# A change to a kernel

A Trainium2 kernel in raw Bass. Each change is traced through the code before it is run; then its result is given, and at the end why.

## The inputs

From the reference program:

~~~python
kernel_name = 'mk_xattn_ffn_d1_seqx_r4_0d354f'
~~~

The reference program's inputs, by name, type and shape:

~~~text
x: float32 [4, 512, 256]
ctx_1024: float32 [4, 512, 256]
mask_Bx1x1xS2_ff0: float32 [4, 1, 1, 512]
L0_xattn_W_Q: float32 [16, 256, 64]
L0_xattn_W_K: float32 [16, 256, 64]
L0_xattn_W_V: float32 [16, 256, 64]
L0_xattn_W_O: float32 [16, 64, 256]
L0_xattn_b_Q: float32 [16, 64]
L0_xattn_b_K: float32 [16, 64]
L0_xattn_b_V: float32 [16, 64]
L0_xattn_b_O: float32 [256]
L0_ffn_shared_w1: float32 [512, 256]
L0_ffn_shared_w2: float32 [256, 512]
L0_ffn_expert_w1: float32 [8, 512, 256]
L0_ffn_expert_w2: float32 [8, 256, 512]
L0_ffn_router_w: float32 [8, 256]
L0_ffn_ln_gamma: float32 [256]
L0_ffn_ln_beta: float32 [256]
~~~

## The kernel

This version passes the check below. Parts that the changes do not touch are left out, as marked.

~~~python
from contextlib import ExitStack
import concourse.bass as bass
from concourse import mybir
F32 = mybir.dt.float32
F32R = mybir.dt.float32r
U32 = mybir.dt.uint32
I32 = mybir.dt.int32
ALU = mybir.AluOpType
ACT = mybir.ActivationFunctionType
AX = mybir.AxisListType
P = 128
B, S, D = 4, 512, 256
T = B * S
NT = T // P
KT = D // P
H, DH = 16, 64
HP = H // 2
QT = S // P
F = 512
FT = F // P
NE = 8
EPS = 1e-5
# ... lines 23 to 28 left out
S_ALL = P * QT * (QT + 1) // 2
T_UNITS = [[0], [1, 3], [2]]
T_W = [S - P * j for j in range(QT)]
T_OFF = {0: 0, 1: T_W[0], 3: T_W[0] + T_W[1], 2: T_W[0] + T_W[1] + T_W[3]}
def wait_alone(eng, s, value, passed):
    eng.wait_ge(s, value)
    eng.sem_inc(passed, 1)
def attention(nc, ap, zt):
    with ExitStack() as ctx:
        def sb(name, shape, dt=F32):
            return ctx.enter_context(nc.sbuf_tensor(name, shape, dt))
# ... lines 40 to 44 left out
def attention_seen_keys(nc, x, ctx_t, mask, wkqv, bkq_d, ident_d, zt, xh, xl, lowest, future):
    ctx = ExitStack()
    with ctx:
        def sb(name, shape, dt=F32):
            return ctx.enter_context(nc.sbuf_tensor(name, shape, dt))
        def sem(name):
            return ctx.enter_context(nc.semaphore(name))
# ... lines 52 to 54 left out
        ident = sb("ident", [P, P])
# ... lines 56 to 60 left out
        stats = sb("stats", [P, 2, QT, 6])
        mv = sb("mv", [P, 2, QT, 2])
        var_eps = sb("var_eps", [P, 2, QT])
        neg_half = sb("neg_half", [P, QT])
        rstd = sb("rstd", [P, 2, QT])
# ... lines 66 to 72 left out
        NSB = 4
        sc = sb("sc", [P, NSB, S_ALL])
        mx = sb("mx", [P, NSB, QT])
# ... lines 76 to 83 left out
        pps = ctx.enter_context(nc.psum_tensor("pps", [P, 2, 512], F32))
        SB_ = [(0, 0), (0, P), (1, 0), (2, 0)]
# ... lines 86 to 89 left out
        s_zero, s_gp, s_tab, passed = sem("s_zero"), sem("s_gp"), sem("s_tab"), sem("passed")
# ... lines 91 to 98 left out
        C = {s_wkq: 16, s_wv: 16, s_skq: 3, s_sv: 2, s_proj: 3 * B, s_hi: 4 * B, s_lo: 4 * B,
# ... lines 100 to 102 left out
        def at(turn, s, k):
            return turn * C[s] + (C[s] + k)
# ... lines 105 to 108 left out
        def split(index, last=False):
# ... lines 110 to 112 left out
        def projected(index, last=False):
# ... lines 114 to 124 left out
        def schedule(eng, step):
            for k in range(-5, 0):
                step(0, k, False)
            with eng.Fori(0, HP - 1) as hp:
                for k in range(NH):
                    step(hp, k, False)
            for k in range(NH):
                step(HP - 1, k, True)
# ... lines 133 to 152 left out
            def turn(hp, last):
                if not last:
                    sp.wait_ge(s_skq, at(hp, s_skq, C[s_skq]))
                    sp.dma_start(wraw[:, 0:2], wkqv[hp + 1, :, 0:2]).then_inc(s_wkq, 16)
                    sp.wait_ge(s_sv, at(hp, s_sv, C[s_sv]))
                    sp.dma_start(wraw[:, 2], wkqv[hp + 1, :, 2]).then_inc(s_wv, 16)
                for u in range(B):
                    sp.wait_ge(s_za, at(hp, s_za, 2 * u + 2))
                    sp.dma_start(zt[hp, :, u * S:(u + 1) * S], zz[:, u % 2]).then_inc(s_zo[u % 2], 16)
# ... lines 162 to 167 left out
        def _(pool):
# ... lines 169 to 179 left out
            def power(b):
                pool.wait_ge(s_ve, b + 1)
                pool.tensor_tensor(rstd[:, b % 2], var_eps[:, b % 2], neg_half[:], ALU.pow).then_inc(s_rstd, 1)
# ... lines 183 to 216 left out
            def step(turn, k, last_turn):
                if head(k + 2, last_turn):
                    n = k + 2
                    wait_alone(pool, s_rc, at(turn, s_rc, n + 1), passed)
                    for i in range(QT):
                        e = sc[:, n % NSB, S_OFF[i]:S_OFF[i] + S_W[i]]
                        pool.tensor_tensor(e, e, rc[:, n % NSB, i:i + 1].to_broadcast([P, S_W[i]]), ALU.mult).then_inc(s_nrm, 1)
                if not last_turn:
                    if k == 1:
                        split_kq(turn, 1)
                    if k == 4:
                        split_v(turn, 1)
            schedule(pool, step)
        @block.tensor
        def _(pe):
# ... lines 232 to 243 left out
            def project(turn, which, u, last_turn, between=None):
# ... lines 245 to 270 left out
            def scores(turn, n):
# ... lines 272 to 274 left out
                for i in range(QT):
                    bank, col = SB_[i]
# ... lines 277 to 286 left out
            def turn_probs(turn, n, units):
                if 0 in units:
                    pe.wait_ge(s_nrm, at(turn, s_nrm, 4 * n + 4))
                for m in units:
                    tiles = T_UNITS[m]
# ... lines 292 to 311 left out
            def step(turn, k, last_turn):
# ... lines 313 to 330 left out
        def _(act):
# ... lines 332 to 347 left out
            def high(turn, which, u, last_turn):
                n = unit(which, u)
                act.wait_ge(s_proj, at(turn, s_proj, projected(n, last_turn)))
                src = pps[:, n % 2, :]
# ... lines 352 to 354 left out
                elif which == Q_:
                    for s in range(2):
                        rows = slice(s * DH, (s + 1) * DH)
# ... lines 358 to 376 left out
            def z_copy(turn, n):
                u, s = n // 2, n % 2
                rows = slice(s * DH, (s + 1) * DH)
# ... lines 380 to 383 left out
            def step(turn, k, last_turn):
                if k >= 0:
                    probs_high(turn, k)
                if head(k + 2, last_turn):
                    exps(turn, k + 2)
                for which, u in step_projections(k, last_turn):
                    high(turn, which, u, last_turn)
                if k >= 0:
                    z_copy(turn, k)
            schedule(act, step)
        @block.vector
        def _(dve):
# ... lines 396 to 435 left out
            def low(turn, which, u, last_turn):
                n = unit(which, u)
                src = pps[:, n % 2, :]
# ... lines 439 to 442 left out
                elif which == Q_:
                    for s in range(2):
                        rows = slice(s * DH, (s + 1) * DH)
# ... lines 446 to 459 left out
            def masked_max(turn, n):
# ... lines 461 to 463 left out
                for i in range(QT):
                    bank, col = SB_[i]
# ... lines 466 to 470 left out
            def negate_max(turn, n):
# ... lines 472 to 475 left out
                dve.tensor_tensor(lowest[:, u], lowest[:, u], mx[:, n % NSB, :], ALU.min).then_inc(s_low, 1)
            def reciprocal(turn, n):
                dve.wait_ge(s_exp, at(turn, s_exp, 4 * n + 4))
                dve.reciprocal(rc[:, n % NSB, :], rs[:, n % NSB, :]).then_inc(s_rc, 1)
            def probs_low(turn, n, m):
# ... lines 481 to 483 left out
                dve.tensor_tensor(pl[:, n % 2, o:o + w], tps[:, g % 2, 0:w], ph[:, n % 2, o:o + w].bitcast(F32),
                                  ALU.subtract).then_inc(s_pl, 1)
            def z_add(turn, n):
                u, s = n // 2, n % 2
                rows = slice(s * DH, (s + 1) * DH)
                dve.wait_ge(s_zc, at(turn, s_zc, n + 1))
                dve.tensor_tensor(zz[rows, u % 2, :], zps[DH:P, :], zz[rows, u % 2, :], ALU.add).then_inc(s_za, 1)
            def step(turn, k, last_turn):
# ... lines 492 to 512 left out
def attention_all_keys(nc, ap, zt, xh, xl, lowest, future):
    ctx = ExitStack()
    with ctx:
        def sb(name, shape, dt=F32):
            return ctx.enter_context(nc.sbuf_tensor(name, shape, dt))
        def sem(name):
            return ctx.enter_context(nc.semaphore(name))
        ident, ones = sb("ident_a", [P, P]), sb("ones_a", [P, P])
# ... lines 521 to 531 left out
        sc = sb("sc_a", [P, S])
        mx, nm, rs, rc = (sb(n, [P, 1]) for n in ("mx_a", "nm_a", "rs_a", "rc_a"))
        pt = sb("pt", [P, QT, P])
        zz = sb("zz_a", [P, S])
        pps = ctx.enter_context(nc.psum_tensor("pps_a", [P, 3, S], F32))
# ... lines 537 to 541 left out
        a_in, a_gp, a_near, a_count, a_again, passed = (sem(n) for n in (
            "a_in", "a_gp", "a_near", "a_count", "a_again", "a_passed"))
        a_ld, a_kqv, a_copy, a_vt, a_sc, a_vec, a_nm, a_exp, a_p, a_pt, a_ptc, a_z, a_out = (sem(n) for n in (
            "a_ld", "a_kqv", "a_copy", "a_vt", "a_sc", "a_vec", "a_nm", "a_exp", "a_p", "a_pt", "a_ptc", "a_z", "a_out"))
        UNITS = [(s, i) for s in range(2) for i in range(QT)]
        C = {a_ld: 48, a_kqv: 1, a_copy: 3, a_vt: 1, a_sc: 8, a_vec: 63, a_nm: 8, a_exp: 8, a_p: 8, a_pt: 8, a_ptc: 8,
             a_z: 8, a_out: 16}
        block = ctx.enter_context(nc.Block())
        def loops(eng, turn):
            eng.wait_ge(a_again, 1)
# ... lines 552 to 557 left out
        def _(sp):
            sp.dma_start(ident[:], ap["ident"]).then_inc(a_in, 16)
            sp.dma_start(bias[:], ap["bkq"]).then_inc(a_in, 16)
            def turn(hp, b, at):
                sp.wait_ge(a_out, at(a_out, 0))
                sp.dma_start(w[:], ap["wkqv"][hp]).then_inc(a_ld, 16)
                sp.dma_start(mask[:], ap["mask"][b]).then_inc(a_ld, 16)
                sp.dma_start(c[:], ap["ctx_t"].rearrange("p k (b n) -> b p k n", b=B)[b]).then_inc(a_ld, 16)
                sp.wait_ge(a_z, at(a_z, 8))
                sp.wait_ge(a_vec, at(a_vec, C[a_vec]))
                sp.dma_start(zt.rearrange("h p (b n) -> h b p n", b=B)[hp, b], zz[:]).then_inc(a_out, 16)
# ... lines 569 to 581 left out
        def _(pe):
# ... lines 583 to 585 left out
            def turn(hp, b, at):
# ... lines 587 to 598 left out
                for g, (s, i) in enumerate(UNITS):
                    rows = slice(s * DH, (s + 1) * DH)
                    pe.wait_ge(a_z, at(a_z, g))
                    pe.matmul(sps[:], kqv[rows, 1, i * P:(i + 1) * P], kqv[rows, 0, :], start=True, stop=True).then_inc(a_sc, 1)
# ... lines 603 to 612 left out
        def _(act):
            def turn(hp, b, at):
                for g in range(len(UNITS)):
                    act.wait_ge(a_nm, at(a_nm, g + 1))
                    act.activation(sc[:], sc[:], ACT.Exp, bias=nm[:], scale=SCALE, accum_out=rs[:]).then_inc(a_exp, 1)
            loops(act, turn)
        @block.vector
        def _(dve):
            dve.memset(ones[:], 1.0).then_inc(a_near, 1)
            dve.scalar_tensor_tensor(out=near[:], in0=lowest[:], scalar=-W8 * FAR_BELOW, in1=future[:],
                                     op0=ALU.add, op1=ALU.is_lt).then_inc(a_near, 1)
            dve.wait_ge(a_near, 2)
            dve.tensor_reduce(nears[:], near[:].rearrange("p b i -> p (b i)"), AX.X, ALU.add).then_inc(a_near, 1)
# ... lines 626 to 631 left out
            def turn(hp, b, at):
                done = [0]
                def link(ins):
                    done[0] += 1
                    ins.then_inc(a_vec, 1)
                    dve.wait_ge(a_vec, at(a_vec, done[0]))
# ... lines 638 to 642 left out
                for which in (0, 1):
                    dve.tensor_scalar(kqv[:, which, :], pps[:, which, :], bias[:, bass.ds(hp, 1), which], None, ALU.add).then_inc(a_copy, 1)
# ... lines 645 to 647 left out
                for g, (s, i) in enumerate(UNITS):
# ... lines 649 to 658 left out
                    dve.tensor_scalar(nm[:], mx[:], -SCALE, None, ALU.mult).then_inc(a_nm, 1)
                    dve.wait_ge(a_exp, at(a_exp, g + 1))
                    link(dve.reciprocal(rc[:], rs[:]))
                    dve.tensor_scalar(sc[:], sc[:], rc[:], None, ALU.mult).then_inc(a_p, 1)
                    dve.wait_ge(a_pt, at(a_pt, g + 1))
                    dve.tensor_copy(pt[:], tps[:]).then_inc(a_ptc, 1)
                    dve.wait_ge(a_z, at(a_z, g + 1))
                    link(dve.tensor_copy(zz[s * DH:(s + 1) * DH, diag], zps[s * DH:(s + 1) * DH, :]))
                assert done[0] == C[a_vec], done
# ... lines 668 to 673 stand in the diff
            return ctx.enter_context(nc.sbuf_tensor(name, shape, dt))
        keep = {
            "x2": sb("x2", [P, NT, D]),
            "h": sb("h", [P, NT, D]),
            "slot": sb("slot", [P, NT], U32),
            "prob": sb("prob", [P, NT]),
            "expert": sb("expert", [P, NA], I32),
            "ident": sb("ident2", [P, P]),
            "t1": sb("t1", [P, NE + 1, KT, F], F32R),
            "t2": sb("t2", [P, NE + 1, FT, D], F32R),
            "s1": sb("s1", [P, NE + 1, F]),
            "s2": sb("s2", [P, NE + 1, D]),
# ... lines 686 to 688 left out
def route(nc, ap, zt, rows_in, x2, h, slot, prob, expert, ident, t1, t2, s1, s2):
    ctx = ExitStack()
    with ctx:
        def sb(name, shape, dt=F32):
            return ctx.enter_context(nc.sbuf_tensor(name, shape, dt))
        def sem(name):
            return ctx.enter_context(nc.semaphore(name))
        wo = sb("wo", [P, HP, D])
# ... lines 697 to 709 stand in the diff
        rstd = sb("rstd2", [P, QT])
        neg_half = sb("neg_half2", [P, QT])
        numbers = sb("numbers", [P, NA])
        before = sb("before", [P, P])
# ... lines 714 to 719 left out
        ends = sb("ends", [P, 2, NE])
        first = sb("first", [P, NE])
        pos = sb("pos", [P, NT, NE])
        fslot = sb("fslot", [P, NT])
# ... lines 724 to 775 stand in the diff
                pool.sem_inc(s, c)
            pool.memset(zero[:], 0.0).then_inc(r_gp, 1)
            pool.memset(neg_half[:], -0.5).then_inc(r_gp, 1)
            pool.memset(ones[:], 1.0).then_inc(r_gp, 1)
            pool.iota(numbers[:], pattern=[[1, NA]], base=0, channel_multiplier=0,
                      allow_small_or_imprecise_dtypes=True).then_inc(r_gp, 1)
            pool.wait_ge(r_gp, 4)
            pool.affine_select(out=before[:], in_=ones[:], compare_op=ALU.is_gt, fill=0.0, base=0,
# ... lines 784 to 794 stand in the diff
                pool.tensor_tensor(hb, hb, rows[:, 1:2, :].to_broadcast([P, QT, D]), ALU.mult).then_inc(r_hg, 1)
                pool.wait_ge(r_hx, at(b, r_hx, 0))
# ... lines 797 to 837 stand in the diff
            pe.wait_ge(r_bv, 1)
# ... lines 839 to 850 stand in the diff
                pe.wait_ge(r_add, at(b, r_add, 4 * k + 4))
                pe.matmul(wps[:, 0, :], ones[:], wsum[:, k % 2, 0:F], start=True, stop=True)
                pe.matmul(wps[:, 1, 0:D], ones[:], wsum[:, k % 2, F:], start=True, stop=True).then_inc(r_sum, 1)
            def logits(b):
                pe.wait_ge(r_h, at(b, r_h, 1))
                pe.wait_ge(r_hc, at(b, r_hc, 0))
                for kt in range(KT):
                    for t in range(QT):
                        last = pe.transpose(hps[:, kt, t * P:(t + 1) * P], hx[:, t, kt * P:(kt + 1) * P], ident[:])
                last.then_inc(r_ht, 1)
                pe.wait_ge(r_hc, at(b, r_hc, 1))
                pe.wait_ge(r_e, at(b, r_e, 0))
                for t in range(QT):
# ... lines 864 to 877 stand in the diff
            pe.matmul(cps[:, 0], before[:], hot[:], start=True, stop=True)
# ... lines 879 to 959 stand in the diff
                    done[0] += 1
                    ins.then_inc(r_link, 1)
                    dve.wait_ge(r_link, at(b, r_link, done[0]))
                def wide(v):
                    return v.rearrange("p (t o) -> p t o", o=1).to_broadcast([P, QT, NE])
                m, e, below, cand = (small[:, n] for n in range(4))
# ... lines 966 to 973 stand in the diff
                link(dve.reciprocal(pr, es))
                link(dve.tensor_tensor(prob[:].rearrange("p (b t) -> p b t", b=B)[:, b], pr, em, ALU.mult))
                link(dve.tensor_tensor(below, e, wide(em), ALU.is_lt))
                link(dve.scalar_tensor_tensor(out=cand, in0=below, scalar=float(NE), in1=iota, op0=ALU.mult, op1=ALU.add))
# ... lines 978 to 990 stand in the diff
            def link(ins):
                done[0] += 1
                ins.then_inc(r_tail, 1)
                dve.wait_ge(r_tail, done[0])
            rank, total = cps[:, 0], cps[:, 1]
            link(dve.tensor_copy(count[:, 0], total))
            src, dst = 0, 1
            for k in (1, 2, 4, 8):
                link(dve.tensor_copy(count[:, dst, 0:k], count[:, src, 0:k]))
                link(dve.tensor_tensor(count[:, dst, k:], count[:, src, k:], count[:, src, 0:NT - k], ALU.add))
                src, dst = dst, src
# ... lines 1002 to 1013 left out
            link(dve.tensor_tensor(first[:], ends[:, a], first[:], ALU.subtract))
            link(dve.tensor_tensor(pos[:], count[:, src], total, ALU.subtract))
            link(dve.tensor_tensor(pos[:], pos[:], rank, ALU.add))
            link(dve.scalar_tensor_tensor(out=pos[:], in0=first[:].rearrange("p (o n) -> p o n", o=1).to_broadcast([P, NT, NE]),
# ... lines 1018 to 1030 stand in the diff
    with ctx:
        def sb(name, shape, dt=F32):
            return ctx.enter_context(nc.sbuf_tensor(name, shape, dt))
        def ps(name):
            return ctx.enter_context(nc.psum_tensor(name, [P, 2, 512], F32))
        def sem(name):
            return ctx.enter_context(nc.semaphore(name))
        hb = sb("hb", [P, 2, D])
        hh, hl = sb("hh", [P, 2, KT, P], F32R), sb("hl", [P, 2, KT, P], F32R)
        zf = sb("zf", [P, 2, F])
# ... lines 1041 to 1059 stand in the diff
            if not isinstance(j, int) or 2 * j + m >= 0:
                eng.wait_ge(s, j * 2 + (m + 1))
        def after_dma(eng, s, n):
            j, m = n
            if not isinstance(j, int) or 2 * j + m >= 0:
                eng.wait_ge(s[m % 2], j * 16 + 16 * (m // 2 + 1))
        def there(n):
            j, m = n
            return not isinstance(j, int) or 0 <= 2 * j + m < NA
        def number(n):
            return n[0] * 2 + n[1]
        def schedule(eng, step):
            def at(m):
                return lambda k: (0, m + k)
            for m in LEAD:
                step(at(m))
            with eng.Fori(0, BODY) as j:
                for m in (LEAD.stop, LEAD.stop + 1):
                    step(lambda k, m=m: (j, m + k))
            for m in (NA - 2, NA - 1, NA):
                step(at(m))
        block = ctx.enter_context(nc.Block())
        @block.sync
        def _(sp):
# ... lines 1084 to 1089 stand in the diff
                step(lambda k, m=m: (0, m + k))
# ... lines 1091 to 1121 stand in the diff
                return pe.value_load(expert[0:1, bass.ds(number(n), 1)], min_val=0, max_val=NE)
            def step(i):
                n = i(2)
                if there(n):
# ... lines 1126 to 1151 left out
                if there(n):
# ... lines 1153 to 1157 left out
                    for v, j in parts:
                        last = pe.matmul(yps[:, k, 0:D], v[:, k, j, :], t2[:, bass.ds(e, 1), j, :].rearrange("p o n -> p (o n)"),
                                         start=((v, j) == parts[0]), stop=((v, j) == parts[-1]))
                    last.then_inc(f_y, 1)
            schedule(pe, step)
# ... lines 1163 to 1168 stand in the diff
                    after(act, f_ht, n)
                    after(act, f_f, i(0))
                    act.activation(hh[:, k].rearrange("p t n -> p (t n)"), hps[:, k, 0:D], ACT.Copy).then_inc(f_hh, 1)
                n = i(0)
# ... lines 1173 to 1176 left out
                    act.activation(gh[:, k].rearrange("p t n -> p (t n)"), gps[:, k, :], ACT.Copy).then_inc(f_gh, 1)
                n = i(1)
                if there(n):
                    k = n[1] % 2
# ... lines 1181 to 1187 stand in the diff
                return dve.value_load(expert[0:1, bass.ds(number(n), 1)], min_val=0, max_val=NE)
            def step(i):
                n = i(2)
                if there(n):
                    k = n[1] % 2
                    after(dve, f_hh, n)
                    dve.tensor_tensor(hl[:, k].rearrange("p t n -> p (t n)"), hps[:, k, 0:D],
                                      hh[:, k].bitcast(F32).rearrange("p t n -> p (t n)"), ALU.subtract).then_inc(f_hl, 1)
                n = i(1)
                if there(n):
# ... lines 1198 to 1201 left out
                    dve.tensor_tensor(zf[:, k], fps[:, k, :], s1[:, bass.ds(e, 1), :].rearrange("p o n -> p (o n)"), ALU.mult).then_inc(f_z, 1)
                n = i(0)
                if there(n):
                    k = n[1] % 2
                    after(dve, f_gh, n)
                    dve.tensor_tensor(gl[:, k].rearrange("p t n -> p (t n)"), gps[:, k, :],
                                      gh[:, k].bitcast(F32).rearrange("p t n -> p (t n)"), ALU.subtract).then_inc(f_gl, 1)
                n = i(-1)
                if there(n):
                    k = n[1] % 2
                    e = block_expert(n)
                    after(dve, f_y, n)
# ... lines 1214 to 1225 stand in the diff
    import concourse.bacc as _bacc
    from concourse import mybir as _mybir
    from concourse.bass_utils import run_bass_kernel_spmd as _run
    a = {k: _np.asarray(v) for k, v in inputs.items()}
# ... lines 1230 to 1254 left out
    rows_in, rows_out = (nc.dram_tensor(n, (NA * P, D), _mybir.dt.float32, kind="Internal").ap() for n in ("rows_in", "rows_out"))
# ... lines 1256 to 1258 left out
~~~

## The check

Each version is built for the chip and then run in the instruction-level simulator with its race detector on. The run must end, and the outputs must be finite and agree with the reference within bounds. A version can fail by a data race, a semaphore race, a deadlock, NaN or inf, wrong values, a read of memory that it has not written, or a refusal by the build. The simulator fills memory that was never written with NaN and refuses most reads of bytes that still belong to an earlier tile.

## Change 1, to the kernel above

~~~diff
--- before.py
+++ after.py
@@ -668,6 +668,7 @@
             loops(dve, turn)
 NB = NT + NE - 1
 NA = NT + NB
+NS = NT // 2
 def feed_forward(nc, ap, zt, rows_in, rows_out, out):
     with ExitStack() as ctx:
         def sb(name, shape, dt=F32):
@@ -697,13 +698,14 @@
         rows = sb("rows", [P, 3, D])
         wr = sb("wr", [P, KT, NE])
         bv = sb("bv", [P, HP])
-        bvw = sb("bvw", [P, HP, P])
         zs = sb("zs", [P, 2, HP, P])
         hx = sb("hx", [P, QT, D])
         hs = sb("hs", [P, KT, S])
-        ww = sb("ww", [P, 2, KT * F + FT * D])
-        wa = sb("wa", [P, 2, KT * F + FT * D])
+        bvw = hs[:].rearrange("p k (g n) -> p (k g) n", n=P)
+        ww = sb("ww", [P, 3, KT * F + FT * D])
+        wa = sb("wa", [P, KT * F + FT * D])
         wsum = sb("wsum", [P, 2, F + D])
+        over = sb("over", [P, F + D])
         stats = sb("stats2", [P, QT, 6])
         mv = sb("mv2", [P, QT, 2])
         ve = sb("ve2", [P, QT])
@@ -724,52 +726,65 @@
         ended = sb("ended", [P, NB, NE])
         fexp = sb("fexp", [P, NB])
         zero = sb("zero", [P, D])
-        ops = ctx.enter_context(nc.psum_tensor("ops", [P, 2, 512], F32))
+        NO = 3
+        ops = ctx.enter_context(nc.psum_tensor("ops", [P, NO, 512], F32))
         hps = ctx.enter_context(nc.psum_tensor("hps", [P, 2, 512], F32))
         wps = ctx.enter_context(nc.psum_tensor("wps", [P, 2, 512], F32))
-        rps = ctx.enter_context(nc.psum_tensor("rps", [P, QT, NE], F32))
-        cps = ctx.enter_context(nc.psum_tensor("cps", [P, 2, NT, NE], F32))
+        last_ps = ctx.enter_context(nc.psum_tensor("last_ps", [P, 512], F32))
+        rps = last_ps[:, 0:QT * NE].rearrange("p (t e) -> p t e", t=QT)
+        cps = last_ps[:, 256:512].rearrange("p (a t e) -> p a t e", a=2, t=NT)
         r_in, r_gp, r_x, r_bv, r_bo, r_xb, passed, r_fill = (sem(n) for n in (
             "r_in", "r_gp", "r_x", "r_bv", "r_bo", "r_xb", "r_passed", "r_fill"))
         r_z = [sem("r_z0"), sem("r_z1")]
-        r_w = [sem(f"r_w{k}") for k in range(2)]
-        r_abs, r_sgn, r_add, r_sum, r_size, r_big, r_t = (sem(n) for n in (
-            "r_abs", "r_sgn", "r_add", "r_sum", "r_size", "r_big", "r_t"))
+        r_w = [sem(f"r_w{k}") for k in range(3)]
+        r_abs, r_add, r_sum, r_size, r_over, r_div, r_round, r_t = (sem(n) for n in (
+            "r_abs", "r_add", "r_sum", "r_size", "r_over", "r_div", "r_round", "r_t"))
         r_o, r_res, r_dve, r_link, r_ve, r_pow, r_n2, r_hg, r_h, r_ht, r_hc, r_log, r_e, r_ez = (sem(n) for n in (
             "r_o", "r_res", "r_dve", "r_link", "r_ve", "r_pow", "r_n2", "r_hg", "r_h", "r_ht", "r_hc", "r_log", "r_e", "r_ez"))
-        r_hot, r_cnt, r_tail, r_rows, r_sct, r_hx = sem("r_hot"), sem("r_cnt"), sem("r_tail"), sem("r_rows"), sem("r_sct"), sem("r_hx")
-        NNORM, NSOFT = 5 * QT, 8
-        C = {r_z[0]: 32, r_z[1]: 32, r_o: QT, r_res: QT, r_dve: NNORM, r_link: NSOFT, r_ve: 2, r_pow: 2, r_n2: 1, r_hg: 1,
+        r_hot, r_cnt, r_tail, r_rows, r_hx = sem("r_hot"), sem("r_cnt"), sem("r_tail"), sem("r_rows"), sem("r_hx")
+        NNORM, NSOFT = 2 * QT, 8
+        C = {r_z[0]: 32, r_z[1]: 32, r_o: QT, r_xb: 1, r_res: QT, r_dve: NNORM, r_link: NSOFT, r_ve: 1, r_pow: 1, r_n2: 1, r_hg: 1,
              r_h: 1, r_ht: 1, r_hc: 1, r_hx: 1, r_log: 1, r_e: 1, r_ez: 1,
-             r_w[0]: 32, r_w[1]: 16, r_abs: 3, r_sgn: 3, r_add: 12, r_sum: 3, r_size: 6, r_big: 6, r_t: 6}
+             r_w[0]: 16, r_w[1]: 16, r_w[2]: 16, r_abs: 3, r_add: 12, r_sum: 3, r_size: 6, r_over: 6, r_div: 6, r_round: 3, r_t: 3}
         WK = 3
         TURNS = (NE + 1) // WK
         assert TURNS * WK == NE + 1 and TURNS == B - 1
         W1 = KT * F
         def at(turn, s, k):
             return turn * C[s] + (C[s] + k)
-        def wait_reuse(eng, turn, k):
-            eng.wait_ge(r_t, at(turn, r_t, (0, -2, 2)[k]))
+        def bank(t):
+            return t % NO
+        def turns(eng, turn):
+            with eng.Fori(0, TURNS - 1) as b:
+                turn(b, True)
+            turn(TURNS - 1, False)
         block = ctx.enter_context(nc.Block())
         @block.sync
         def _(sp):
-            for d, s in ((ident, "ident"), (wo, "wo"), (rows, "rows"), (wr, "wr"), (bv, "bv")):
+            for d, s in ((wo, "wo"), (bv, "bv"), (rows, "rows"), (ident, "ident"), (wr, "wr")):
                 sp.dma_start(d[:], ap[s]).then_inc(r_in, 16)
             sp.dma_start(x2[:], ap["x"].rearrange("(t p) d -> p t d", p=P)).then_inc(r_x, 16)
-            def heads_out(b):
+            def heads_out(b, tiles=range(QT)):
                 zv = zt.rearrange("h p (b t q) -> b t p h q", b=B, q=P)
-                for t in range(QT):
+                for t in tiles:
                     sp.wait_ge(r_o, at(b, r_o, t - 1))
                     sp.dma_start(zs[:, t % 2], zv[b, t]).then_inc(r_z[t % 2], 16)
-            heads_out(0)
+            def weights(b):
+                for k in range(WK):
+                    sp.wait_ge(r_t, at(b, r_t, k - 2))
+                    sp.dma_start(ww[:, k], ap["w"][b * WK + k]).then_inc(r_w[k], 16)
+            def turn(b, more):
+                heads_out(b + 1)
+                if more:
+                    weights(b + 1)
+            heads_out(0, (0, 1))
+            weights(0)
+            heads_out(0, (2, 3))
             sp.wait_ge(r_gp, 1)
-            sp.dma_start(rows_in[T:].rearrange("(n p) d -> p n d", p=P),
+            sp.dma_start(rows_in[NS * P:(NS + NB) * P].rearrange("(n p) d -> p n d", p=P),
                          zero[:].rearrange("p (o d) -> p o d", o=1).to_broadcast([P, NB, D])).then_inc(r_fill, 16)
-            with sp.Fori(0, B - 1) as b:
-                for k in range(WK):
-                    wait_reuse(sp, b, k)
-                    sp.dma_start(ww[:, k % 2], ap["w"][b * WK + k]).then_inc(r_w[k % 2], 16)
-                heads_out(b + 1)
+            turns(sp, turn)
+            sp.wait_ge(r_fill, 16)
         @block.gpsimd
         def _(pool):
             for s, c in C.items():
@@ -784,11 +799,12 @@
                                pattern=[[1, P]], channel_multiplier=-1).then_inc(r_gp, 1)
             pool.wait_ge(r_x, 16)
             pool.wait_ge(r_bv, 2)
-            pool.tensor_tensor(x2[:], x2[:], rows[:, 0:1, :].to_broadcast([P, NT, D]), ALU.add).then_inc(r_xb, 1)
-            def powers(b):
-                for k in range(2):
-                    pool.wait_ge(r_ve, at(b, r_ve, k + 1))
-                    pool.tensor_tensor(rstd[:], ve[:], neg_half[:], ALU.pow).then_inc(r_pow, 1)
+            def add_bias(b):
+                xb = x2[:].rearrange("p (b t) d -> p b t d", b=B)[:, b]
+                pool.tensor_tensor(xb, xb, rows[:, 0:1, :].to_broadcast([P, QT, D]), ALU.add).then_inc(r_xb, 1)
+            def power(b):
+                pool.wait_ge(r_ve, at(b, r_ve, 1))
+                pool.tensor_tensor(rstd[:], ve[:], neg_half[:], ALU.pow).then_inc(r_pow, 1)
             def scale_shift(b):
                 hb = h[:].rearrange("p (b t) d -> p b t d", b=B)[:, b]
                 wait_alone(pool, r_n2, at(b, r_n2, 1), passed)
@@ -797,41 +813,31 @@
                 wait_alone(pool, r_hg, at(b, r_hg, 1), passed)
                 pool.tensor_tensor(hx[:], hb, rows[:, 2:3, :].to_broadcast([P, QT, D]), ALU.add).then_inc(r_h, 1)
             def size_sums(b, k):
-                a1 = wa[:, k % 2, 0:W1].rearrange("p (t n) -> p t n", t=KT)
-                a2 = wa[:, k % 2, W1:].rearrange("p (t n) -> p t n", t=FT)
-                pool.wait_ge(r_sum, at(b, r_sum, k - 1 if k != 1 else -1))
+                a1 = wa[:, 0:W1].rearrange("p (t n) -> p t n", t=KT)
+                a2 = wa[:, W1:].rearrange("p (t n) -> p t n", t=FT)
+                pool.wait_ge(r_sum, at(b, r_sum, (0, -1, 1)[k]))
                 wait_alone(pool, r_abs, at(b, r_abs, k + 1), passed)
                 pool.tensor_tensor(wsum[:, k % 2, 0:F], a1[:, 0], a1[:, 1], ALU.add).then_inc(r_add, 1)
                 pool.tensor_tensor(wsum[:, k % 2, F:], a2[:, 0], a2[:, 1], ALU.add).then_inc(r_add, 1)
                 for j in range(2, FT):
                     wait_alone(pool, r_add, at(b, r_add, 4 * k + j), passed)
                     pool.tensor_tensor(wsum[:, k % 2, F:], wsum[:, k % 2, F:], a2[:, j], ALU.add).then_inc(r_add, 1)
-            def ternary(b, k):
-                pool.wait_ge(r_sgn, at(b, r_sgn, k + 1))
-                wait_alone(pool, r_big, at(b, r_big, 2 * k + 2), passed)
-                e = b * WK + k
-                pool.tensor_tensor(t1[:, bass.ds(e, 1)].rearrange("p o t n -> p (o t n)"), wa[:, k % 2, 0:W1], ww[:, k % 2, 0:W1],
-                                   ALU.mult).then_inc(r_t, 1)
-                pool.tensor_tensor(t2[:, bass.ds(e, 1)].rearrange("p o t n -> p (o t n)"), wa[:, k % 2, W1:], ww[:, k % 2, W1:],
-                                   ALU.mult).then_inc(r_t, 1)
-            powers(0)
+            def turn(b, more):
+                add_bias(b + 1)
+                if more:
+                    for k in range(WK - 1):
+                        size_sums(b + 1, k)
+                power(b + 1)
+                scale_shift(b + 1)
+                if more:
+                    size_sums(b + 1, WK - 1)
+            add_bias(0)
+            for k in range(WK - 1):
+                size_sums(0, k)
+            power(0)
             scale_shift(0)
-            with pool.Fori(0, B - 1) as b:
-                size_sums(b, 0)
-                size_sums(b, 1)
-                ternary(b, 0)
-                size_sums(b, 2)
-                ternary(b, 1)
-                powers(b + 1)
-                ternary(b, 2)
-                scale_shift(b + 1)
-            pool.wait_ge(r_fill, 16)
-            pool.wait_ge(r_rows, 16 * B)
-            pool.wait_ge(r_hx, at(B - 1, r_hx, 1))
-            pool.wait_ge(r_tail, TAIL)
-            for t in range(NT):
-                pool.indirect_dma_start(rows_in, bass.IndirectOffsetOnAxis(ap=slot[:, t:t + 1], axis=0), h[:, t, :], None).then_inc(r_sct, 16)
-            pool.wait_ge(r_sct, 16 * NT)
+            size_sums(0, WK - 1)
+            turns(pool, turn)
         @block.tensor
         def _(pe):
             pe.wait_ge(r_in, 80)
@@ -839,12 +845,12 @@
             for g in range(HP):
                 last = pe.matmul(wps[:, 1, 0:D], bvw[:, g, :], wo[:, g, :], start=(g == 0), stop=(g == HP - 1))
             last.then_inc(r_bo, 1)
-            def project(b):
-                for t in range(QT):
+            def project(b, tiles=range(QT)):
+                for t in tiles:
                     pe.wait_ge(r_z[t % 2], at(b, r_z[t % 2], 16 * (t // 2 + 1)))
-                    pe.wait_ge(r_res, at(b, r_res, t - 1))
+                    pe.wait_ge(r_res, at(b, r_res, max(t - NO + 1, 0)))
                     for g in range(HP):
-                        last = pe.matmul(ops[:, t % 2, 0:D], zs[:, t % 2, g, :], wo[:, g, :], start=(g == 0), stop=(g == HP - 1))
+                        last = pe.matmul(ops[:, bank(t), 0:D], zs[:, t % 2, g, :], wo[:, g, :], start=(g == 0), stop=(g == HP - 1))
                     last.then_inc(r_o, 1)
             def sizes(b, k):
                 pe.wait_ge(r_size, at(b, r_size, 2 * k))
@@ -864,14 +870,17 @@
                     for kt in range(KT):
                         last = pe.matmul(rps[:, t, :], hs[:, kt, t * P:(t + 1) * P], wr[:, kt, :], start=(kt == 0), stop=(kt == 1))
                 last.then_inc(r_log, 1)
+            def turn(b, more):
+                sizes(b, 0)
+                project(b + 1, (0,))
+                sizes(b, 1)
+                project(b + 1, (1, 2))
+                sizes(b, 2)
+                project(b + 1, (3,))
+                logits(b)
             pe.wait_ge(r_gp, 3)
             project(0)
-            with pe.Fori(0, B - 1) as b:
-                sizes(b, 0)
-                sizes(b, 1)
-                project(b + 1)
-                sizes(b, 2)
-                logits(b)
+            turns(pe, turn)
             logits(B - 1)
             pe.wait_ge(r_hot, B)
             pe.wait_ge(r_gp, 5)
@@ -879,81 +888,74 @@
             pe.matmul(cps[:, 1], ones[:], hot[:], start=True, stop=True).then_inc(r_cnt, 1)
         @block.scalar
         def _(act):
-            def weights(b, k):
-                act.wait_ge(r_w[k % 2], at(b, r_w[k % 2], 16 * (k // 2 + 1)))
-                act.activation(wa[:, k % 2], ww[:, k % 2], ACT.Abs).then_inc(r_abs, 1)
-                act.wait_ge(r_abs, at(b, r_abs, k + 1))
-                act.activation(ww[:, k % 2], ww[:, k % 2], ACT.Sign).then_inc(r_sgn, 1)
-            def router(b):
+            def sizes(b, k):
+                act.wait_ge(r_w[k], at(b, r_w[k], 16))
+                act.wait_ge(r_add, at(b, r_add, 4 * k))
+                act.activation(wa[:], ww[:, k], ACT.Abs).then_inc(r_abs, 1)
+            def router(b, loop_half=False):
                 act.wait_ge(r_ht, at(b, r_ht, 1))
                 act.wait_ge(r_log, at(b, r_log, 0))
                 act.activation(hs[:], hps[:], ACT.Copy).then_inc(r_hc, 1)
                 act.activation(h[:].rearrange("p (b t) d -> p b t d", b=B)[:, b], hx[:], ACT.Copy).then_inc(r_hx, 1)
                 wait_alone(act, r_hx, at(b, r_hx, 1), passed)
-                act.dma_start(rows_in[0:T].rearrange("(b t p) d -> b p t d", b=B, p=P)[b],
+                at_row = b * S if loop_half else (NB * P + b * S)
+                act.dma_start(rows_in[bass.ds(at_row, S)].rearrange("(t p) d -> p t d", p=P),
                               h[:].rearrange("p (b t) d -> p b t d", b=B)[:, b]).then_inc(r_rows, 16)
                 act.wait_ge(r_e, at(b, r_e, 1))
                 act.activation(small[:, 1], small[:, 0], ACT.Exp).then_inc(r_ez, 1)
-            with act.Fori(0, B - 1) as b:
-                for k in range(WK):
-                    weights(b, k)
-                router(b)
+            def turn(b, more):
+                if more:
+                    for k in range(WK):
+                        sizes(b + 1, k)
+                router(b, more)
+            for k in range(WK):
+                sizes(0, k)
+            turns(act, turn)
             router(B - 1)
+            act.wait_ge(r_rows, 16 * B)
         @block.vector
         def _(dve):
             dve.wait_ge(r_in, 80)
-            dve.tensor_copy(bvw[:], bv[:].rearrange("p (h o) -> p h o", o=1).to_broadcast([P, HP, P])).then_inc(r_bv, 1)
+            dve.tensor_copy(bvw, bv[:].rearrange("p (h o) -> p h o", o=1).to_broadcast([P, HP, P])).then_inc(r_bv, 1)
             dve.wait_ge(r_bo, 1)
             dve.tensor_tensor(rows[:, 0, :], rows[:, 0, :], wps[:, 1, 0:D], ALU.add).then_inc(r_bv, 1)
-            dve.wait_ge(r_xb, 1)
+            def tile(v, b, t):
+                return v[:, bass.ds(b * QT + t, 1), :].rearrange("p o d -> p (o d)")
+            def residual(b, t):
+                dve.wait_ge(r_xb, at(b, r_xb, 1))
+                dve.wait_ge(r_o, at(b, r_o, t + 1))
+                dve.tensor_tensor(tile(x2, b, t), ops[:, bank(t), 0:D], tile(x2, b, t), ALU.add).then_inc(r_res, 1)
             def norms(b):
-                done = [0]
-                def link(ins):
-                    done[0] += 1
-                    ins.then_inc(r_dve, 1)
-                    dve.wait_ge(r_dve, at(b, r_dve, done[0]))
-                def tile(v, t):
-                    return v[:, bass.ds(b * QT + t, 1), :].rearrange("p o d -> p (o d)")
-                def norm(src, k):
-                    for t in range(QT):
-                        dve.bn_stats(stats[:, t, :], tile(src, t)).then_inc(r_dve, 1)
-                    done[0] += QT
-                    wait_alone(dve, r_dve, at(b, r_dve, done[0]), passed)
-                    for t in range(QT):
-                        dve.bn_aggr(mv[:, t, :], stats[:, t, :]).then_inc(r_dve, 1)
-                    done[0] += QT
-                    wait_alone(dve, r_dve, at(b, r_dve, done[0]), passed)
-                    dve.tensor_scalar(ve[:], mv[:, :, 1], EPS, None, ALU.add).then_inc(r_ve, 1)
-                    dve.wait_ge(r_pow, at(b, r_pow, k + 1))
-                    for t in range(QT):
-                        last = dve.tensor_scalar(tile(h, t), tile(src, t), mv[:, t, 0:1], rstd[:, t:t + 1], ALU.subtract, ALU.mult)
-                        if k == 0:
-                            last.then_inc(r_dve, 1)
-                    if k == 0:
-                        done[0] += QT
-                        wait_alone(dve, r_dve, at(b, r_dve, done[0]), passed)
-                    else:
-                        last.then_inc(r_n2, 1)
+                wait_alone(dve, r_res, at(b, r_res, QT), passed)
                 for t in range(QT):
-                    dve.wait_ge(r_o, at(b, r_o, t + 1))
-                    dve.tensor_tensor(tile(x2, t), ops[:, t % 2, 0:D], tile(x2, t), ALU.add).then_inc(r_res, 1)
-                wait_alone(dve, r_res, at(b, r_res, QT), passed)
-                norm(x2, 0)
-                norm(h, 1)
-                assert done[0] == C[r_dve], done
+                    dve.bn_stats(stats[:, t, :], tile(x2, b, t)).then_inc(r_dve, 1)
+                wait_alone(dve, r_dve, at(b, r_dve, QT), passed)
+                for t in range(QT):
+                    dve.bn_aggr(mv[:, t, :], stats[:, t, :]).then_inc(r_dve, 1)
+                dve.wait_ge(r_dve, at(b, r_dve, 2 * QT))
+                dve.tensor_scalar(ve[:], mv[:, :, 1], 1.0 + EPS, EPS * EPS, ALU.mult, ALU.add).then_inc(r_ve, 1)
+                dve.wait_ge(r_pow, at(b, r_pow, 1))
+                for t in range(QT):
+                    last = dve.tensor_scalar(tile(h, b, t), tile(x2, b, t), mv[:, t, 0:1], rstd[:, t:t + 1], ALU.subtract, ALU.mult)
+                last.then_inc(r_n2, 1)
             def weights(b, k):
                 e = bass.ds(b * WK + k, 1)
                 sc1, sc2 = s1[:, e, :].rearrange("p o n -> p (o n)"), s2[:, e, :].rearrange("p o n -> p (o n)")
                 dve.wait_ge(r_sum, at(b, r_sum, k + 1))
                 dve.tensor_scalar(sc1, wps[:, 0, :], 1.0 / D, 1e-5, ALU.mult, ALU.max).then_inc(r_size, 1)
                 dve.tensor_scalar(sc2, wps[:, 1, 0:D], 1.0 / F, 1e-5, ALU.mult, ALU.max).then_inc(r_size, 1)
-                dve.wait_ge(r_size, at(b, r_size, 2 * k + 2))
-                a1 = wa[:, k % 2, 0:W1].rearrange("p (t n) -> p t n", t=KT)
-                a2 = wa[:, k % 2, W1:].rearrange("p (t n) -> p t n", t=FT)
-                dve.scalar_tensor_tensor(out=a1, in0=a1, scalar=2.0, in1=s1[:, e, :].to_broadcast([P, KT, F]),
-                                         op0=ALU.mult, op1=ALU.is_gt).then_inc(r_big, 1)
-                dve.scalar_tensor_tensor(out=a2, in0=a2, scalar=2.0, in1=s2[:, e, :].to_broadcast([P, FT, D]),
-                                         op0=ALU.mult, op1=ALU.is_gt).then_inc(r_big, 1)
+                wait_alone(dve, r_size, at(b, r_size, 2 * k + 2), passed)
+                dve.reciprocal(over[:, 0:F], sc1).then_inc(r_over, 1)
+                dve.reciprocal(over[:, F:], sc2).then_inc(r_over, 1)
+                dve.wait_ge(r_over, at(b, r_over, 2 * k + 2))
+                for first, size, tiles, sc in ((0, W1, KT, over[:, 0:F]), (W1, FT * D, FT, over[:, F:])):
+                    wv = ww[:, k, first:first + size].rearrange("p (t n) -> p t n", t=tiles)
+                    dve.tensor_tensor(wv, wv, sc.rearrange("p (o n) -> p o n", o=1).to_broadcast([P, tiles, size // tiles]), ALU.mult).then_inc(r_div, 1)
+                dve.wait_ge(r_div, at(b, r_div, 2 * k + 2))
+                dve.tensor_scalar(ww[:, k], ww[:, k], ROUND, ROUND, ALU.add, ALU.subtract).then_inc(r_round, 1)
+                dve.wait_ge(r_round, at(b, r_round, k + 1))
+                dve.tensor_scalar(t1[:, e].rearrange("p o t n -> p (o t n)"), ww[:, k, 0:W1], 1.0, -1.0, ALU.min, ALU.max)
+                dve.tensor_scalar(t2[:, e].rearrange("p o t n -> p (o t n)"), ww[:, k, W1:], 1.0, -1.0, ALU.min, ALU.max).then_inc(r_t, 1)
             def softmax(b):
                 done = [0]
                 def link(ins):
@@ -966,8 +968,8 @@
                 mx, em, es, ix, pr = (tiny[:, n] for n in range(5))
                 iota = numbers[:, 0:NE].rearrange("p (o n) -> p o n", o=1).to_broadcast([P, QT, NE])
                 dve.wait_ge(r_log, at(b, r_log, 1))
-                link(dve.tensor_reduce(mx, rps[:], AX.X, ALU.max))
-                dve.tensor_tensor(m, rps[:], wide(mx), ALU.subtract).then_inc(r_e, 1)
+                link(dve.tensor_reduce(mx, rps, AX.X, ALU.max))
+                dve.tensor_tensor(m, rps, wide(mx), ALU.subtract).then_inc(r_e, 1)
                 dve.wait_ge(r_ez, at(b, r_ez, 1))
                 link(dve.tensor_reduce(em, e, AX.X, ALU.max))
                 link(dve.tensor_reduce(es, e, AX.X, ALU.add))
@@ -978,13 +980,20 @@
                 link(dve.tensor_reduce(ix, cand, AX.X, ALU.min))
                 dve.tensor_tensor(hot[:].rearrange("p (b t) e -> p b t e", b=B)[:, b], iota, wide(ix), ALU.is_equal).then_inc(r_hot, 1)
                 assert done[0] == C[r_link], done
+            def turn(b, more):
+                weights(b, 0)
+                residual(b + 1, 0)
+                weights(b, 1)
+                residual(b + 1, 1)
+                residual(b + 1, 2)
+                weights(b, 2)
+                residual(b + 1, 3)
+                norms(b + 1)
+                softmax(b)
+            for t in range(QT):
+                residual(0, t)
             norms(0)
-            with dve.Fori(0, B - 1) as b:
-                weights(b, 0)
-                weights(b, 1)
-                norms(b + 1)
-                weights(b, 2)
-                softmax(b)
+            turns(dve, turn)
             softmax(B - 1)
             dve.wait_ge(r_cnt, 1)
             done = [0]
@@ -1018,13 +1027,14 @@
                                           scalar=float(P), in1=pos[:], op0=ALU.mult, op1=ALU.add))
             link(dve.tensor_tensor(pos[:], pos[:], hot[:], ALU.mult))
             link(dve.tensor_reduce(fslot[:], pos[:], AX.X, ALU.add))
-            link(dve.tensor_scalar(slot[:], fslot[:], float(T), None, ALU.add))
+            link(dve.tensor_scalar(slot[:], fslot[:], float(NS * P), None, ALU.add))
             link(dve.tensor_tensor(ended[:], numbers[:, 0:NB].rearrange("p (n o) -> p n o", o=1).to_broadcast([P, NB, NE]),
                                    end.to_broadcast([P, NB, NE]), ALU.is_ge))
             link(dve.tensor_reduce(fexp[:], ended[:], AX.X, ALU.add))
-            link(dve.tensor_scalar(expert[:, NT:NA], fexp[:], 1.0, float(NE), ALU.add, ALU.min))
-            link(dve.tensor_scalar(expert[:, 0:NT], numbers[:, 0:NT], 0.0, None, ALU.mult))
+            link(dve.tensor_scalar(expert[:], numbers[:], 0.0, None, ALU.mult))
+            link(dve.tensor_scalar(expert[:, NS:NS + NB], fexp[:], 1.0, float(NE), ALU.add, ALU.min))
             assert done[0] == TAIL, done[0]
+ROUND = 1.5 * 2.0 ** 23
 TAIL = 29
 def run_experts(nc, rows_in, rows_out, out, x2, h, slot, prob, expert, ident, t1, t2, s1, s2):
     ctx = ExitStack()
@@ -1041,19 +1051,18 @@
         gf = sb("gf", [P, 2, F])
         gh, gl = sb("gh", [P, 2, FT, P], F32R), sb("gl", [P, 2, FT, P], F32R)
         yb = sb("yb", [P, 2, D])
-        GB = 4
-        ysh = sb("ysh", [P, GB, D])
-        yrt = sb("yrt", [P, GB, D])
+        ysh = sb("ysh", [P, NT, D])
+        yrt = sb("yrt", [P, NT, D])
         hps, fps, gps, yps = ps("hps3"), ps("fps"), ps("gps"), ps("yps")
         f_ld = [sem("f_ld0"), sem("f_ld1")]
         f_st = [sem("f_st0"), sem("f_st1")]
         f_ht, f_hh, f_hl, f_f, f_z, f_silu, f_gt, f_gh, f_gl, f_y, f_yb, passed = (sem(n) for n in (
             "f_ht", "f_hh", "f_hl", "f_f", "f_z", "f_silu", "f_gt", "f_gh", "f_gl", "f_y", "f_yb", "f_passed"))
-        f_sh = [sem(f"f_sh{k}") for k in range(GB)]
-        f_rt = [sem(f"f_rt{k}") for k in range(GB)]
+        f_sh = [sem(f"f_sh{k}") for k in range(3)]
+        f_rt, f_sct = sem("f_rt"), sem("f_sct")
         f_mid, f_sum, f_out = sem("f_mid"), sem("f_sum"), sem("f_out")
-        LEAD = range(-4, 3)
-        BODY = (NA - 5) // 2
+        LEAD = range(-4, NS - 3)
+        BODY = (NA - 2 - LEAD.stop) // 2
         assert LEAD.stop + 2 * BODY == NA - 2
         def after(eng, s, n):
             j, m = n
@@ -1084,6 +1093,8 @@
             def step(i):
                 n = i(4)
                 if there(n):
+                    if isinstance(n[0], int) and n[1] == NS:
+                        sp.wait_ge(f_sct, 16 * NT)
                     after(sp, f_ht, i(2))
                     sp.dma_start(hb[:, n[1] % 2], rows_in.rearrange("(n p) d -> n p d", p=P)[number(n)]).then_inc(f_ld[n[1] % 2], 16)
             for m in LEAD:
@@ -1091,31 +1102,28 @@
             with sp.Fori(0, BODY - 1) as j:
                 for m in (LEAD.stop, LEAD.stop + 1):
                     step(lambda k, m=m: (j, m + k))
-            sh = rows_out.rearrange("(t p) d -> t p d", p=P)
-            for s in range(2):
-                sp.wait_ge(f_st[s], 16 * ((NA + 1 - s) // 2))
-            for t in range(NT):
-                if t >= GB:
-                    sp.wait_ge(f_mid, t - GB + 1)
-                sp.dma_start(ysh[:, t % GB], sh[t]).then_inc(f_sh[t % GB], 16)
+            sh = rows_out.rearrange("(t p) d -> p t d", p=P)
+            for n in (NS - 2, NS - 1):
+                sp.wait_ge(f_st[n % 2], 16 * (n // 2 + 1))
+            sp.dma_start(ysh[:, 0:NS], sh[:, 0:NS]).then_inc(f_sh[0], 16)
+            for t in range(NS, NT):
+                n = NB + t
+                sp.wait_ge(f_st[n % 2], 16 * (n // 2 + 1))
+                sp.dma_start(ysh[:, t], sh[:, n]).then_inc(f_sh[1 + t % 2], 16)
             for t in range(NT):
                 sp.wait_ge(f_sum, t + 1)
                 sp.dma_start(out.rearrange("(t p) d -> t p d", p=P)[t], x2[:, t, :]).then_inc(f_out, 16)
             sp.wait_ge(f_out, 16 * NT)
         @block.gpsimd
         def _(pool):
-            def step(i):
-                n = i(-1)
-                if there(n):
-                    after(pool, f_yb, n)
-                    pool.dma_start(rows_out.rearrange("(n p) d -> n p d", p=P)[number(n)], yb[:, n[1] % 2]).then_inc(f_st[n[1] % 2], 16)
-            schedule(pool, step)
-            for s in range(2):
-                pool.wait_ge(f_st[s], 16 * ((NA + 1 - s) // 2))
             for t in range(NT):
-                if t >= GB:
-                    pool.wait_ge(f_sum, t - GB + 1)
-                pool.indirect_dma_start(yrt[:, t % GB, :], None, rows_out, bass.IndirectOffsetOnAxis(ap=slot[:, t:t + 1], axis=0)).then_inc(f_rt[t % GB], 16)
+                pool.indirect_dma_start(rows_in, bass.IndirectOffsetOnAxis(ap=slot[:, t:t + 1], axis=0), h[:, t, :], None).then_inc(f_sct, 16)
+            for n in (NS + NB - 2, NS + NB - 1):
+                pool.wait_ge(f_st[n % 2], 16 * (n // 2 + 1))
+            for t in range(NT):
+                pool.indirect_dma_start(yrt[:, t, :], None, rows_out, bass.IndirectOffsetOnAxis(ap=slot[:, t:t + 1], axis=0)).then_inc(f_rt, 16)
+            pool.wait_ge(f_sh[0], 16)
+            pool.tensor_tensor(x2[:, 0:NS], x2[:, 0:NS], ysh[:, 0:NS], ALU.add).then_inc(f_mid, 1)
         @block.tensor
         def _(pe):
             def block_expert(n):
@@ -1163,6 +1171,9 @@
         @block.scalar
         def _(act):
             def step(i):
+                n = i(-2)
+                if there(n):
+                    store(n)
                 n = i(2)
                 if there(n):
                     k = n[1] % 2
@@ -1181,7 +1192,11 @@
                     after(act, f_z, n)
                     after(act, f_gt, i(-1))
                     act.activation(gf[:, k], zf[:, k], ACT.Silu).then_inc(f_silu, 1)
+            def store(n):
+                after(act, f_yb, n)
+                act.dma_start(rows_out.rearrange("(n p) d -> n p d", p=P)[number(n)], yb[:, n[1] % 2]).then_inc(f_st[n[1] % 2], 16)
             schedule(act, step)
+            store((0, NA - 1))
         @block.vector
         def _(dve):
             def block_expert(n):
@@ -1214,12 +1229,15 @@
                     after_dma(dve, f_st, i(-3))
                     dve.tensor_tensor(yb[:, k], yps[:, k, 0:D], s2[:, bass.ds(e, 1), :].rearrange("p o n -> p (o n)"), ALU.mult).then_inc(f_yb, 1)
             schedule(dve, step)
+            dve.wait_ge(f_rt, 16 * NT)
             for t in range(NT):
-                dve.wait_ge(f_sh[t % GB], 16 * (t // GB + 1))
-                dve.tensor_tensor(x2[:, t, :], x2[:, t, :], ysh[:, t % GB], ALU.add).then_inc(f_mid, 1)
-                dve.wait_ge(f_mid, t + 1)
-                dve.wait_ge(f_rt[t % GB], 16 * (t // GB + 1))
-                dve.scalar_tensor_tensor(out=x2[:, t, :], in0=yrt[:, t % GB], scalar=prob[:, t:t + 1], in1=x2[:, t, :],
+                if t < NS:
+                    dve.wait_ge(f_mid, 1)
+                else:
+                    dve.wait_ge(f_sh[1 + t % 2], 16 * ((t - NS) // 2 + 1))
+                    dve.tensor_tensor(x2[:, t, :], x2[:, t, :], ysh[:, t], ALU.add).then_inc(f_mid, 1)
+                    dve.wait_ge(f_mid, t - NS + 2)
+                dve.scalar_tensor_tensor(out=x2[:, t, :], in0=yrt[:, t], scalar=prob[:, t:t + 1], in1=x2[:, t, :],
                                          op0=ALU.mult, op1=ALU.add).then_inc(f_sum, 1)
 def kernel(**inputs):
     import numpy as _np
~~~

### Trace

1. The diff in order.
 - Constants: `NS = 8`, `NB = 23`, `NA = 39`.
 - Route SBUF: `bvw` becomes a view of `hs`, `ww` has 3 slots, `wa` 1, and `over` is new.
 - Route PSUM: `ops` has 3 banks; `rps` and `cps` share `last_ps`.
 - Semaphores: `r_w` x3, `r_over`, `r_div`, `r_round`; `r_xb` joins `C`.
 - SP: loads are reordered and the zero fill moves to tiles 8..30.
 - Pool: bias per b, one power, no `ternary`, no scatter. PE: `project` is interleaved.
 - ACT: only Abs; rows go to tiles 0..7 and 31..38. DVE: one norm, ternary by reciprocal and rounding.
 - Tail: slot base 1024, `expert` refilled.
 - Experts: `ysh`/`yrt` hold 16 tiles, `f_sh` has 3 semaphores, `f_rt` and `f_sct` are single, the lead runs to 4, stores move to ACT, scatter moves here, the final sums are rewritten.

2. Space. Route: `bvw` -4096, `ww` +8192, `wa` -8192, `over` +3072, net -1024 bytes. PSUM is 3+2+2+1 = 8 banks. Experts: the kept tensors are about 134.9 KB, the locals 57344 bytes, near 192.3 KB of about 213 KB. Both fit.

3. `bvw` on `hs`: 2 x 512 elements as 8 x 128. DVE writes it (`r_bv`), PE reads it, and ACT overwrites `hs` only after `r_ht`, which PE raises later in its in-order stream. Closed.

4. `last_ps`: `rps` takes columns 0..31, `cps` 256..511. PE writes `cps` after `pe.wait_ge(r_hot, B)`, which follows DVE's last read of `rps`. Each start clears bits, not data, over the bank (the Trainium skill, PSUM page), and no group is open across another. Closed.

5. Banks of `ops`: tiles use 0, 1, 2, 0. Tile 3 waits for `max(3-2,0)` = 1 residual of its turn, so tile 0 has been read. Tile 0 of the next turn waits for all four. Closed.

6. Weight slots. The load of k waits `at(b, r_t, k - 2)` = 3b+k+1, exactly turn b-1's k finished. For b=0 these are 1, 2, 3, met by the initial 3. ACT's Abs waits `at(b, r_add, 4 * k)`, so all reads of the one `wa` are over. `wsum` waits 0, -1, 1 give the former user of each slot. DVE changes `ww[:, k]` after `r_sum`, which follows Abs. Every in-place DVE link waits on `r_size`, `r_over`, `r_div` or `r_round`, with counts 6, 6, 6, 3 agreeing with `C`.

7. Can route deadlock? Turn 0: PE sizes(0,0) needs Pool sums from the prologue. Pool's size_sums(0,2) follows `power(0)`, which needs norms(0), whose residuals need project(0) and Pool's earlier add_bias(0). In the turn, Pool size_sums(1,0) needs sizes(0,2) on PE and load (1,0), freed by DVE weights(0,0). DVE norms(1) needs `power(1)` after size_sums(1,1), which needs load (1,1), freed by weights(0,1). Router(0) follows ACT sizes(1,2), which needs load (1,2) and eight adds; both precede DVE's softmax wait. Turn 2 with `more` False drops the matching pieces on SP, ACT and Pool. No cycle.

8. Values. Two norms give (x-m)/sqrt(v(1+eps)+eps²), the new `ve`. w/s plus and minus 1.5·2²³ rounds in fp32, then clips to -1..1; the threshold |w|/s > 0.5 matches the old test apart from last-bit ties.

9. Row layout. In the loop b=0,1 go to rows 0 and 512. b=2: 2944+1024 = 3968 = tile 31; b=3 starts at tile 35. The fill covers 1024..3967, slots start at 1024, and `expert` is 0 outside 8..30. SP waits `r_fill` and ACT `r_rows` before the block ends. `TAIL` remains 29 links.

10. Expert schedule. The lead is -4..4, `BODY = (39-2-5)//2` = 16, and 5+32 = 37. SP loads 0..8 in the lead, 9..38 in 15 trips; at m=4 it loads n=8 after `sp.wait_ge(f_sct, 16 * NT)`. Scatters write only tiles 8..30 while SP reads 0..7, so bytes are disjoint. Gathers wait for stores 29 and 30 (240, 256) and read tiles 8..30 while stores 31..38 proceed, also disjoint. The passing code already had 16 scatters in flight unordered.

11. Stores on ACT. Step m stores m-2, whose `yb` DVE made at step m-1. DVE's `yb` for m-1 waits for store m-3, issued in ACT step m-1. The last, 38, is issued after the schedule. Stores of one parity never overlap, since DVE waits for n-2 before writing `yb` n. `f_st` is sound.

12. Final loads. `ysh[:, 0:NS]` is alone on `f_sh[0]`. For t=8..15, n=31..38: `sp.dma_start(ysh[:, t], sh[:, n]).then_inc(f_sh[1 + t % 2], 16)`. t=8, 10, 12, 14 share `f_sh[1]`; t=9, 11, 13, 15 share `f_sh[2]`. DVE waits intermediate values: `dve.wait_ge(f_sh[1 + t % 2], 16 * ((t - NS) // 2 + 1))`, so t=8 needs 16.
 Does anything order load 8 complete before load 10 is issued? SP issues load 8 after store 31, load 9 after store 32, load 10 after `f_st[1]` reaches 16·17 = 272 for store 33. Store 33 depends on `yb` 33 and the expert pipeline; none of it waits on `f_sh`. DVE's first `f_sh` wait comes after its whole schedule. So loads 8 and 10 may be in flight together.

13. The Trainium skill's DMA page says completion is not FIFO per issuing engine, and that two DMAs in flight sharing one semaphore let a wait pass before the first has landed. Sixteen of the increments may be partly load 10's while `ysh[:, 8]` is incomplete. Only the last wait on each semaphore (64) is a full total. The removed version kept `f_sh[t % GB]` sound with `sp.wait_ge(f_mid, t - GB + 1)`; that guard is gone.

14. The other tail semaphores: `f_rt` is waited at 256, its full total; `f_mid` gets 1 from Pool and then DVE's own, with waits 2..9 following each increment; `f_sum` is raised by DVE alone; `f_out` is a total. These close.

15. Weighing. Route and the row layout hold. The one fault is `f_sh[1]` and `f_sh[2]` with several unordered loads and intermediate waits. In time the loads are about two tiles apart and likely land in order, so values may well be right, yet nothing orders the increments. A checker of semaphore ordering should report a wait that different increments can meet. Some doubt remains, as that report depends on how DMAs of one queue are treated.

Verdict before the run: it fails with a semaphore race (chance of passing: 40 in 100).

### Result

The version failed with a semaphore race.

~~~text
SemaphoreRace: DVE (I-6132) waits for semaphore $223 f_sh1 >= 16, which can be met by SP (I-4682) (incremented it to 16) and also by SP (I-4690) (incremented it to 48): on hardware the wait may pass after either.
~~~

## Trying a fix

Steps 12 and 13 found this: `f_sh1` is `f_sh[1]`, the DVE wait for 16 is tile 8's, and the SP increments to 16 and 48 are its first and third loads, tiles 8 and 12. Each load must await its predecessor on that semaphore.

~~~diff
--- before.py
+++ after.py
@@ -1110,4 +1110,6 @@
                 n = NB + t
                 sp.wait_ge(f_st[n % 2], 16 * (n // 2 + 1))
+                if t >= NS + 2:
+                    sp.wait_ge(f_sh[1 + t % 2], 16 * ((t - NS) // 2))
                 sp.dma_start(ysh[:, t], sh[:, n]).then_inc(f_sh[1 + t % 2], 16)
             for t in range(NT):
~~~

SP now waits 16, 32 and 48 on each of the two semaphores before the next load there, so every later increment follows those that DVE's wait counts. The totals stay 64 and no memory is added. SP waits only on loads it has already issued, so no deadlock arises. What remains is a fault hidden behind this one. Chance of passing: 80 in 100.

The patched version passed the check.

The pass confirms that ordering each load behind the one before it on its semaphore ends the race; the patched version was not run on a chip. The patch cures the fault: each later increment is now ordered after those that DVE's wait counts. "Each load must await its predecessor" overstates it: a semaphore per load would also do, and would keep the overlap of same-parity loads given up here. The wide gathers from `rows_out` passed too.

## Why change 1 failed

An increment that a wait did not count, and that is large enough to stand in for one that it counted, is safe only when ordered after the wait or after the increments that it counted. The Trainium skill's DMA page adds that completion is not FIFO per issuing engine. Before the change, SP's wait on `f_mid` held a reload until DVE had consumed the earlier tile. A chip could add an incomplete `ysh` tile; no run here shows how often.

The trace in hindsight. The forecast was right, and steps 12 and 13 decided it. The result settles the doubt in step 15: being on one issuing queue did not make these increments ordered for the checker. It names a later load than step 12's tile 10. That "likely land in order" was a guess.

Step 10 judged the gather by its runtime rows, 8 to 30, though its operand is all of `rows_out` while stores to tiles 31 to 38 could be in flight. The patched version keeps that wide operand and passes, so the check did not report it.

To carry over. When a change gives every DMA its own buffer and drops the wait that paced reloads, check whether several loads still share a semaphore with intermediate waits. Each load in flight needs its own semaphore, or each load must wait for the one before it on that semaphore, or each load must be ordered after the consumer's wait for the one before it, as the removed `f_mid` wait did, or the consumer must wait for the full total.
